# A change to a kernel

A Trainium2 kernel in Tile. Each change is traced through the code before it is run; then its result is given, and at the end why.

## The inputs

From the reference program:

~~~python
kernel_name = 'mk_gnn_ffn_d1_gnn_r8_b6500b'
def setup_inputs(seed: int=0):
    np.random.seed(seed)
    _w = jnp.asarray
    def _rec_inputs():
        import jax
        import jax.numpy as jnp
        _gk = jax.random.key(seed)
        x = -0.0002928 + 1 * jax.random.normal(jax.random.fold_in(_gk, 1), (2048, 256), jnp.float32)
        _s = jax.random.randint(jax.random.fold_in(_gk, 2), (32768,), 0, 2048, jnp.int32)
        _d = jax.random.randint(jax.random.fold_in(_gk, 3), (32768,), 0, 2048, jnp.int32)
        _loop = jnp.arange(2048, dtype=jnp.int32)
        src = jnp.concatenate([_s, _d, _loop])
        dst = jnp.concatenate([_d, _s, _loop])
        _o = jnp.argsort(dst, stable=True)
        src = src[_o]
        dst = dst[_o]
        edge_weight = 0.000469736 + 0.999927 * jax.random.normal(jax.random.fold_in(_gk, 12), (67584,), jnp.float32)
        node_vec1 = jax.random.uniform(jax.random.fold_in(_gk, 13), (2048, 1), jnp.float32, 0.0, 1)
        return (x, src, dst, edge_weight, node_vec1)
    x, src, dst, edge_weight, node_vec1 = _rec_inputs()
    def _L0_gnn_setup():
        import jax, jax.numpy as jnp
        import numpy as np
        IN_FEATURES = 2048
        OUT_FEATURES = 2048
        NNZ = 125000
        BATCH = 256
        key = jax.random.key(seed)
        k1, k2, k3 = jax.random.split(key, 3)
        x = jax.random.normal(k1, (IN_FEATURES, BATCH), dtype=jnp.float32)
        values = jax.random.normal(k2, (NNZ,), dtype=jnp.float32)
        indices = jax.random.randint(k3, (2, NNZ), 0, OUT_FEATURES, dtype=jnp.int64)
        bias = jnp.zeros((OUT_FEATURES, 1), dtype=jnp.float32)
        return {'x': x, 'values': values, 'indices': indices, 'bias': bias}
    _L0_gnn_all = _L0_gnn_setup()
    _L0_gnn_in = {k: v for k, v in _L0_gnn_all.items() if k in ()}
    del _L0_gnn_all
    def _L0_ffn_setup():
        import jax, jax.numpy as jnp
        import numpy as np
        TOP_K = 2
        LN_EPS = 1e-05
        key = jax.random.key(seed)
        ks = jax.random.split(key, 8)
        B, S, D, E, H = (16, 1024, 256, 8, 1024)
        x = jax.random.normal(ks[0], (B, S, D), dtype=jnp.float32)
        Wr = jax.random.normal(ks[1], (D, E), dtype=jnp.float32) * 0.1
        br = jnp.zeros((E,), dtype=jnp.float32)
        ln_g = jnp.ones((E, D), dtype=jnp.float32)
        ln_b = jnp.zeros((E, D), dtype=jnp.float32)
        W1 = jax.random.normal(ks[2], (E, D, H), dtype=jnp.float32) * (1.0 / np.sqrt(D))
        b1 = jnp.zeros((E, H), dtype=jnp.float32)
        W2 = jax.random.normal(ks[3], (E, H, D), dtype=jnp.float32) * (1.0 / np.sqrt(H))
        b2 = jnp.zeros((E, D), dtype=jnp.float32)
        return {'x': x, 'Wr': Wr, 'br': br, 'ln_g': ln_g, 'ln_b': ln_b, 'W1': W1, 'b1': b1, 'W2': W2, 'b2': b2}
    _L0_ffn_all = _L0_ffn_setup()
    _L0_ffn_in = {k: v for k, v in _L0_ffn_all.items() if k in ('Wr', 'br', 'ln_g', 'ln_b', 'W1', 'b1', 'W2', 'b2')}
    del _L0_ffn_all
    return {'x': x, 'src': src, 'dst': dst, 'edge_weight': edge_weight, 'node_vec1': node_vec1, 'L0_ffn_Wr': _L0_ffn_in['Wr'], 'L0_ffn_br': _L0_ffn_in['br'], 'L0_ffn_ln_g': _L0_ffn_in['ln_g'], 'L0_ffn_ln_b': _L0_ffn_in['ln_b'], 'L0_ffn_W1': _L0_ffn_in['W1'], 'L0_ffn_b1': _L0_ffn_in['b1'], 'L0_ffn_W2': _L0_ffn_in['W2'], 'L0_ffn_b2': _L0_ffn_in['b2']}
~~~

## The kernel

This version passes the check below. Parts that the changes do not touch are left out, as marked.

~~~python
from contextlib import ExitStack
from functools import partial
import concourse.bass as bass
import concourse.tile as tile
from concourse import mybir
from concourse._compat import with_exitstack
from concourse.bass import ds
from concourse.masks import make_identity
F32 = mybir.dt.float32
BF16 = mybir.dt.bfloat16
F16 = mybir.dt.float16
I32 = mybir.dt.int32
AF = mybir.ActivationFunctionType
OP = mybir.AluOpType
AX = mybir.AxisListType
PSUM = bass.MemoryType.PSUM
DRAM = bass.MemoryType.DRAM
WAITS = mybir.DependencyInfo(mybir.DependencyClass.Sync, mybir.DependencyReason.DATA)
P = 128
EPS = 1e-5
@with_exitstack
def kernel_body(
    ctx: ExitStack,
    tc: tile.TileContext,
    x: bass.AP,
    src: bass.AP,
    dst: bass.AP,
    edge_weight: bass.AP,
    node_vec1: bass.AP,
    Wr: bass.AP,
    br: bass.AP,
    ln_g: bass.AP,
    ln_b: bass.AP,
    W1: bass.AP,
    b1: bass.AP,
    W2: bass.AP,
    b2: bass.AP,
    out: bass.AP,
):
    nc = tc.nc
    N, D = x.shape
    NE, _, H = W1.shape
    E = src.shape[0]
    NB = N // P
    EJ = E // P
    KD = D // P
    KH = H // P
    GC = 2
    NG = N // GC
    GQ = NG // P
    RK = NB * GC
    GB = P // GC
# ... lines 53 to 58 stand in the diff
    NF = (2 * N // P + NE - 1) // TT
    NU = NF + NE
    DX = D + NE
    RW = D + 4
    AHEAD = 2
    EARLY = 3
    consts = ctx.enter_context(tc.tile_pool(name="consts", bufs=1))
    small = ctx.enter_context(tc.tile_pool(name="small", bufs=2))
# ... lines 67 to 107 stand in the diff
    nc.gpsimd.iota(tok1, pattern=[[P, NB], [0, 4]], base=1, channel_multiplier=1,
                   allow_small_or_imprecise_dtypes=True)
    spare_r = consts.tile([P, TT], F32, name="spare_r")
    nc.gpsimd.iota(spare_r, pattern=[[P, TT]], base=N, channel_multiplier=1,
                   allow_small_or_imprecise_dtypes=True)
    seen = consts.tile([P, NE], F32, name="seen")
    nc.gpsimd.iota(seen, pattern=[[NB, NE]], base=0, channel_multiplier=0,
                   allow_small_or_imprecise_dtypes=True)
    lists = consts.tile([P, P], F32, name="lists")
    slot_e = consts.tile([P, NU], F32, name="slot_e")
    tile_0 = consts.tile([P, TT, NU], F32, name="tile_0")
    slot_i = consts.tile([1, NU + 2], I32, name="slot_i")
    xr_d = dram.tile([N + TS, RW], F32, name="xr_d")
    y_d = dram.tile([N + TS, D], F32, name="y_d")
    cols_d = dram.tile([NE, P, KH + 2 * KD], F32, name="cols_d")
# ... lines 123 to 156 stand in the diff
        less = find.tile([P, GQ, P], F32, name="less")
        l = less[:, q0:q1, :]
        nc.vector.tensor_tensor(l, pf[:, None, :].to_broadcast([P, q1 - q0, P]),
                                col0[:, q0:q1, None].to_broadcast([P, q1 - q0, P]), OP.is_lt)
        nc.vector.tensor_reduce(blk[:, q0:q1], l, AX.X, OP.add)
        nc.vector.tensor_scalar(blk[:, q0:q1], blk[:, q0:q1], -1.0, 0.0, op0=OP.add, op1=OP.max)
        nc.vector.tensor_copy(blk_i[:, q0:q1], blk[:, q0:q1])
        nc.vector.tensor_scalar(mid[:, q0:q1], blk[:, q0:q1], float(EJ), EJ / 2, op0=OP.mult,
                                op1=OP.add)
    def get_run(q):
        runs[q] = find.tile([P, EJ], I32, name="run", bufs=3)
        nc.gpsimd.indirect_dma_start(
            out=runs[q],
            out_offset=None,
            in_=dst.rearrange("(p j) -> p j", p=P),
# ... lines 172 to 180 stand in the diff
        nc.vector.tensor_scalar(at_i[:, q:q + 1], a, float(E - P), None, op0=OP.min)
        wins[q] = []
        for name, t, dt in (("s", src, I32), ("d", dst, I32), ("w", edge_weight, F32)):
            w = find.tile([P, P], dt, name=f"win_{name}", bufs=3)
            nc.gpsimd.indirect_dma_start(
                out=w,
                out_offset=None,
                in_=one_d(t),
                in_offset=bass.IndirectOffsetOnAxis(ap=at_i[:, q:q + 1], axis=0),
            )
            wins[q].append(w)
    def block_stats(bn, mv, t, blocks):
        for b in blocks:
            nc.vector.bn_stats(bn[:, b, :], t[:, b, :D])
            nc.vector.bn_aggr(mv[:, b, :], bn[:, b, :])
    prep = pool("prep", 2)
    keys = pool("keys", 3)
    hotl = pool("hotl", 2)
    hotr = pool("hotr", 2)
    rowsp = pool("rowsp", 3)
    ps_k = pool("ps_k", 1, space=PSUM)
    ps_a = pool("ps_a", 3, space=PSUM)
    two = lambda t, g, n: t[:, g * GH:(g + 1) * GH, None, :].to_broadcast([P, GH, n // 2, 2])
# ... lines 204 to 256 stand in the diff
            ads[cb] = dram.tile([P, NB, P], F32, name="ad", bufs=CB)
        ad_v = ads[cb].rearrange("(m j) b r -> (j b) m r", m=GB // QP)
        ar = rowsp.tile([P, GH // QP, P], F32, name="ar")
        for m0 in range(0, GH // QP, 4):
            pa = ps_a.tile([P, 4, P], F32, name="pa")
            for m in range(4):
                for i in range(3):
                    for j in range(QP):
                        g = (m0 + m) * QP + j
                        nc.tensor.matmul(pa[j * RK:(j + 1) * RK, m, :], hr[:, g, i, :],
                                         hl[:, g, :], start=(i == 0), stop=(i == 2),
                                         tile_position=(0, j * RK))
            nc.scalar.copy(ar[:, m0:m0 + 4, :], pa)
        nc.sync.dma_start(ad_v[:, h * GH // QP:(h + 1) * GH // QP, :], ar)
        if h == 1:
            acs[cb] = (cols_0, cols_1)[cb // CB % 2].tile([P, NB, P], F32, name="ac")
            nc.sync.dma_start(acs[cb], ads[cb])
    def dense(g, b):
        pa = ps_s.tile([P, 2, 512], F32, name="py1")
        for i in range(2):
            for c in range(CB):
                nc.tensor.matmul(pa[:, i, :DX], acs[g * CB + c][:, b + i, :],
                                 xn_sb[:, g * CB + c, :], start=(c == 0), stop=(c == CB - 1))
        return b, pa
    def add(b, pa):
        nc.vector.tensor_add(acc[:, b:b + 2, :], acc[:, b:b + 2, :], pa[:, :, :DX])
    ads, acs = {}, {}
# ... lines 284 to 316 stand in the diff
            q = n // 4
# ... lines 318 to 335 stand in the diff
            make_cols(n, *hots.pop(n))
            g, k = divmod(n - 2 * CB - 1, 2 * CB)
            if g >= 0 and k < 2 * CB - 1:
# ... lines 339 to 347 stand in the diff
                nc.vector.reciprocal(rs, sd)
# ... lines 349 to 355 stand in the diff
                o = 0
                for rows in (b1_rows, g_rows, be_rows, nv_rows):
                    m = rows.shape[0]
                    nc.tensor.transpose(tr[:, o:o + m], rows, ident[:m, :m])
                    o += m
                for k in range(KD):
                    nc.tensor.matmul(tr[:, nt:nt + NE], ones, wr_sb[:, k, :], start=(k == 0),
                                     stop=(k == KD - 1))
                nc.scalar.copy(cols, tr[:, :nt])
                nv_c = cols[:, NE * (KH + 2 * KD):]
                by_e = consts.tile([P, NE, KH + 2 * KD], F32, name="by_e")
                o = 0
                for lo, m in ((0, KH), (KH, KD), (KH + KD, KD)):
                    nc.vector.tensor_copy(by_e[:, :, lo:lo + m],
                                          cols[:, o:o + NE * m].rearrange("p (e n) -> p e n", n=m))
                    o += NE * m
                nc.sync.dma_start(cols_d.rearrange("e p c -> p e c"), by_e)
                wc = consts.tile([P, KD, NE], F32, name="wc")
# ... lines 374 to 385 stand in the diff
                        nc.tensor.matmul(pl[:, 0, b * NE:(b + 1) * NE], xT[:, 2 * b + k, :],
# ... lines 387 to 394 stand in the diff
                    for k in range(KD):
                        nc.tensor.transpose(pt[:, 2 * b + k, :],
                                            xn_sb[:, b0 + b, k * P:(k + 1) * P], ident)
                xT = rowsp.tile([P, GH // QP, P], F32, name="ar")
                nc.scalar.copy(xT, pt)
            if 6 <= n < 10:
# ... lines 401 to 407 stand in the diff
                nc.vector.tensor_tensor(acc[:, :, D:], xn_sb[:, :, D:],
                                        sd[:, :, None].to_broadcast([P, NB, NE]), OP.mult)
                nc.sync.dma_start(xr_d[N:, :].rearrange("(t p) c -> p t c", p=P),
                                  none[:, None, :].to_broadcast([P, TT, RW]))
                nc.sync.dma_start(y_d[N:, :].rearrange("(t p) d -> p t d", p=P),
                                  none[:, None, :D].to_broadcast([P, TT, D]))
            if n == NH - 3:
                used = small.tile([P, 1], F32, name="used", bufs=1)
                nc.vector.tensor_reduce(used, used_q, AX.X, OP.add)
                used_i = small.tile([1, 1], I32, name="used_i", bufs=1)
                pu = ps_k.tile([P, 3, P], F32, name="pk")[:, 0, :1]
                nc.tensor.matmul(pu, ones, used, start=True, stop=True)
                nc.vector.tensor_copy(used_i, pu[0:1, :])
        for p in late:
            add(*p)
        late = []
    edges.close()
    _, (n_used,) = nc.values_load_multi_w_load_instructions(
        used_i, min_val=0, max_val=E,
        skip_runtime_bounds_check_because="a count of edges",
    )
    xn_d = dram.tile([N, DX], F32, name="xn_d")
    last_g = NB // CB - 1
    with tc.If(n_used < E):
        nc.sync.dma_start(xn_d.rearrange("(b p) d -> p b d", p=P), xn_sb)
        nc.sync.dma_start(acc[:, :, :D], xv)
        for b in range(NB):
            nc.vector.tensor_scalar(acc[:, b, :D], acc[:, b, :D], nv_c[:, b:b + 1], None,
                                    op0=OP.add)
        nc.vector.tensor_tensor(acc[:, :, D:], xn_sb[:, :, D:],
                                sd[:, :, None].to_broadcast([P, NB, NE]), OP.mult)
        for c in range(CB):
            nc.vector.memset(acs[last_g * CB + c], 0.0)
        by_tile = lambda t: t.rearrange("(t p o) -> t p o", p=P, o=1)
        with tc.tile_pool(name="any", bufs=2) as anyp, tc.tile_pool(
            name="ps_any", bufs=2, space=PSUM
        ) as ps_any:
            off = anyp.tile([P, NB], F32, name="off", bufs=1)
            nc.gpsimd.iota(off, pattern=[[-P, NB]], base=0, channel_multiplier=0,
                           allow_small_or_imprecise_dtypes=True)
            with tc.For_i(0, E // P, 1) as t:
                cells = []
                for name, a, dt in (("s_t", src, I32), ("d_t", dst, I32),
# ... lines 451 to 456 left out
                nc.gpsimd.indirect_dma_start(
# ... lines 458 to 460 left out
                    in_offset=bass.IndirectOffsetOnAxis(ap=d_t, axis=0),
# ... lines 462 to 464 left out
                s_b = anyp.tile([P, NB], F32, name="s_b")
                nc.vector.tensor_scalar(s_b, off, s_f, None, op0=OP.add)
                for b in range(NB):
                    hot = anyp.tile([P, P], F32, name="hot")
                    nc.vector.tensor_scalar(hot, iota_p, s_b[:, b:b + 1], w_t, op0=OP.is_equal,
                                            op1=OP.mult)
                    ps = ps_any.tile([P, DX], F32, name="ps")
                    nc.tensor.matmul(ps, hot, g, start=True, stop=True)
                    nc.vector.tensor_add(acc[:, b, :], acc[:, b, :], ps)
    right = lambda name, bufs, **k: ctx.enter_context(
        tc.tile_pool(name=name, bufs=bufs, side="right", reuse_waits="tile", **k))
    NA = 10
    wpool = right("wpool", 1)
    slotp = right("slot", 2)
    ps_x = ctx.enter_context(tc.tile_pool(name="ps_x", bufs=1, side="right", space=PSUM))
    ps_r = ctx.enter_context(tc.tile_pool(name="ps_r", bufs=1, side="right", space=PSUM))
    route_s = ctx.enter_context(ExitStack())
    route = route_s.enter_context(
        tc.tile_pool(name="route", bufs=2, side="right", reuse_waits="tile"))
    def new_set(pool, i, n=TT):
        return (
            pool.tile([P, n, RW], F32, name=f"xs{i}"),
            pool.tile([P, KD, H], F32, name=f"w1_{i}"),
            pool.tile([P, KH, D], F32, name=f"w2_{i}"),
            pool.tile([P, KH + 2 * KD], F32, name=f"ec{i}"),
            pool.tile([P, D], F32, name=f"b2_{i}"),
        )
    def new_head(pool, i, n=TT):
        return (
            pool.tile([P, KD, n * P], F32, name=f"xeT{i}"),
            pool.tile([P, n], F32, name=f"wt{i}"),
            pool.tile([P, n, D], F32, name=f"b2w{i}"),
        )
    class Slot:
# ... lines 499 to 505 stand in the diff
    for i in range(EARLY + NF):
        k = i - EARLY if i - EARLY < LAST else i - EARLY + 2
        if k < NF:
# ... lines 509 to 515 stand in the diff
        counts = ps_r.tile([P, 4, 16, NE], F32, name="counts")
        lists_0 = route.tile([P, P], F32, name="lists_0", bufs=1)
        squares = route.tile([P, NB], F32, name="squares", bufs=1)
        def square(b):
            sq = route.tile([P, D], F32, name="sq")
            nc.scalar.activation(sq, acc[:, b, :D], AF.Square, bias=less_m[:, b:b + 1], scale=1.0,
                                 accum_out=squares[:, b:b + 1])
        def batch(i, b, n):
            return {"i": i, "b": b, "n": n, "full": [P, n, NE]}
        def wide(s, t):
            return t[:, :, None].to_broadcast(s["full"])
        def roots(s):
            s["sd"] = sd2 = route.tile([P, 2, s["n"]], F32, name=f"sd2{s['i']}", bufs=1)
            sq = squares[:, s["b"]:s["b"] + s["n"]]
            nc.scalar.activation(sd2[:, 0, :], sq, AF.Sqrt, bias=eps_sb, scale=1.0 / D)
            nc.scalar.activation(sd2[:, 1, :], sq, AF.Sqrt, bias=eps2_sb, scale=(1.0 + EPS) / D)
        def scales(s):
            b0 = s["b"]
            s["r"] = r = route.tile([P, 2, s["n"]], F32, name=f"r{s['i']}", bufs=1)
            nc.vector.reciprocal(r, s["sd"])
            ms = route.tile([P, s["n"]], F32, name=f"ms{s['i']}", bufs=1)
            nc.vector.tensor_mul(ms, less_m[:, b0:b0 + s["n"]], r[:, 1, :])
            s["rec"] = rec = route.tile([P, s["n"], RW], F32, name=f"rec{s['i']}", bufs=1)
            for j in range(s["n"]):
                nc.scalar.activation(rec[:, j, :D], acc[:, b0 + j, :D], AF.Identity,
                                     bias=ms[:, j:j + 1], scale=r[:, 1, j:j + 1])
            nc.sync.dma_start(y_d[:N, :].rearrange("(b p) d -> p b d", p=P)[:, b0:b0 + s["n"], :],
                              acc[:, b0:b0 + s["n"], :D])
        def logits(s):
            s["z"] = z = route.tile(s["full"], F32, name=f"z{s['i']}", bufs=1)
            nc.vector.tensor_mul(z, acc[:, s["b"]:s["b"] + s["n"], D:], wide(s, s["r"][:, 0, :]))
            nc.vector.tensor_add(z, z, br_sb[:, None, :].to_broadcast(s["full"]))
            s["top"] = route.tile([P, 2, s["n"]], F32, name=f"top{s['i']}", bufs=1)
            s["hit"] = route.tile([P, s["n"], 2, NE], F32, name=f"hit{s['i']}", bufs=1)
        def best(s, i):
            top, hit, rec, z = s["top"], s["hit"], s["rec"], s["z"]
            io = iota_p[:, None, :NE].to_broadcast(s["full"])
# ... lines 553 to 555 left out
            nc.vector.scalar_tensor_tensor(other, other, float(NE), io, op0=OP.mult, op1=OP.add)
            nc.vector.tensor_reduce(rec[:, :, D + i], other, AX.X, OP.min)
            nc.vector.tensor_tensor(hit[:, :, i, :], io,
                                    rec[:, :, D + i:D + i + 1].to_broadcast(s["full"]), OP.is_equal)
            if i == 0:
                nc.vector.scalar_tensor_tensor(z, hit[:, :, 0, :], -3.0e38, z, op0=OP.mult,
                                               op1=OP.add)
        def count(s):
# ... lines 564 to 570 left out
            nc.vector.tensor_reduce(more, sel.rearrange("p b e -> p e b"), AX.X, OP.add)
# ... lines 572 to 574 left out
        def sum_counts(s):
# ... lines 576 to 578 left out
            nc.tensor.matmul(pc, ones_b, seen_b[:, None, :].to_broadcast(s["full"]), start=False,
# ... lines 580 to 584 left out
            nc.tensor.matmul(s["all"], ones_b, s["seen_t"], start=True, stop=True)
# ... lines 586 to 590 left out
        def set_shares(s):
            e, rec = s["odds"], s["rec"]
            both = route.tile([P, s["n"]], F32, name=f"both{s['i']}", bufs=1)
            nc.vector.tensor_scalar(both, e, 1.0, None, op0=OP.add)
            nc.vector.reciprocal(rec[:, :, D + 2], both)
            nc.vector.tensor_mul(rec[:, :, D + 3], e, rec[:, :, D + 2])
            nc.sync.dma_start(
                xr_d[:N, :].rearrange("(b p) c -> p b c", p=P)[:, s["b"]:s["b"] + s["n"], :], rec)
        def places(s):
            at_e = route.tile([P, s["n"], 2, NE], F32, name=f"at_e{s['i']}", bufs=1)
            nc.vector.tensor_tensor(at_e, s["hit"],
                                    s["pc"][:, :, None, :].to_broadcast([P, s["n"], 2, NE]), OP.mult)
            place = route.tile([P, s["n"] * 2], F32, name=f"place{s['i']}", bufs=1)
            nc.vector.tensor_reduce(place, at_e.rearrange("p b i e -> p (b i) e"), AX.X, OP.add)
            place_i = route.tile([P, s["n"] * 2], I32, name=f"place_i{s['i']}", bufs=1)
            nc.vector.tensor_copy(place_i, place)
            spots_i = route.tile([P, 2, s["n"] * 2], I32, name=f"spots_i{s['i']}", bufs=1)
            nc.vector.tensor_scalar(spots_i[:, 0], place_i, P - 1, None, op0=OP.bitwise_and)
            nc.vector.tensor_scalar(spots_i[:, 1], place_i, 7, None, op0=OP.arith_shift_right)
            s["spots"] = spots = route.tile([P, 2, s["n"] * 2, 2], F16, name=f"spots{s['i']}", bufs=1)
            nc.vector.tensor_copy(spots, spots_i[:, :, :, None].to_broadcast([P, 2, s["n"] * 2, 2]))
        def enlist(s):
# ... lines 613 to 615 left out
            each = iota_h[:, None, :].rearrange("p o (a t) -> p o a t", t=2).to_broadcast(hot)
            in_lo = route.tile([P, 2 * NA, P], F16, name="in_lo", bufs=1)[:, :n, :]
            nc.vector.tensor_tensor(split(in_lo), s["spots"][:, 0, :, None, :].to_broadcast(hot),
                                    each, OP.is_equal)
            in_hi = route.tile([P, 2 * NA, P], F16, name="in_hi", bufs=1)[:, :n, :]
            nc.vector.tensor_tensor(split(in_hi), s["spots"][:, 1, :, None, :].to_broadcast(hot),
                                    each, OP.is_equal)
            tk = tok1[:, s["b"]:s["b"] + s["n"], :].rearrange("p b (i t) -> p (b i) t", t=2)
            nc.vector.tensor_tensor(split(in_hi), split(in_hi), tk[:, :, None, :].to_broadcast(hot),
                                    OP.mult)
# ... lines 626 to 632 left out
        def choose(s):
            pos = route.tile([P, NA], F32, name="pos", bufs=1)
            nc.vector.scalar_tensor_tensor(pos, s["pc"][:, :, 0], 1.0, s["sel"][:, :, 0],
                                           op0=OP.add, op1=OP.mult)
            for h in range(2):
                j = slice(h * NA // 2, (h + 1) * NA // 2)
                n = [P, NA // 2, TS]
                nc.vector.tensor_tensor(chosen[:, j, :], pos[:, j, None].to_broadcast(n),
                                        place1[:, None, :].to_broadcast(n), OP.is_equal)
        def choose_rows(s):
            pt = ps_x.tile([P, KD, TS], F32, name="px")
            for j in range(NA):
                for k in range(KD):
                    nc.tensor.matmul(pt[:, k, :], s["rec"][:, j, k * P:(k + 1) * P],
                                     chosen[:, j, :], start=(j == 0 and k == 0),
                                     stop=(j == NA - 1 and k == KD - 1))
            return pt
        def early(ps):
            nc.vector.tensor_tensor(flags[:, 1:1 + EARLY], ps[:, :EARLY], enough[:, :EARLY],
                                    OP.is_ge)
            tk = route.tile([P, EARLY, TT], F32, name="tk_0", bufs=1)
            nc.vector.tensor_tensor(
                tk, listed[:, 0, :].rearrange("p (e t) -> p e t", e=NE)[:, :EARLY, :TT],
                flags[:, 1:1 + EARLY, None].to_broadcast([P, EARLY, TT]), OP.mult)
            to = route.tile([P, EARLY, TT], F32, name="to_0", bufs=1)
            nc.vector.scalar_tensor_tensor(to, tk, 0.5,
                                           spare_r[:, None, :].to_broadcast([P, EARLY, TT]),
                                           op0=OP.is_lt, op1=OP.mult)
            for u in (1, 0, 2):
                nc.vector.scalar_tensor_tensor(tos[whole[u].to], tk[:, u, :], -1.0, to[:, u, :],
                                               op0=OP.add, op1=OP.max)
                get_rows(whole[u], n=NA * P)
            nc.scalar.copy(lists_0, listed[:, 0, :])
        def slots(ps):
            small_t = lambda name, dt=F32: route.tile([P, NE], dt, name=name, bufs=1)
            flag = flags[:, 1:1 + NE]
            tiles_i = small_t("tiles_i", I32)
            nc.vector.tensor_tensor(tiles_i, ps, over, OP.add)
            nc.vector.tensor_scalar(tiles_i, tiles_i, 7, None, op0=OP.arith_shift_right)
            odd_i = small_t("odd_i", I32)
            nc.vector.tensor_scalar(odd_i, tiles_i, 1, None, op0=OP.bitwise_and)
            tiles = route.tile([P, NE + 1], F32, name="tiles", bufs=1)
# ... lines 675 to 679 left out
            nc.vector.scalar_tensor_tensor(n_of[:, 0, :], even, 0.5, flag, op0=OP.mult,
# ... lines 681 to 685 left out
            nc.vector.tensor_scalar(skip[:, 0, :], skip[:, 0, :], float(TT), float(NB),
                                    op0=OP.mult, op1=OP.add)
            nc.vector.tensor_sub(skip[:, 1, :NE - 1], tiles[:, 1:NE], tiles[:, :NE - 1])
            nc.vector.scalar_tensor_tensor(skip[:, 1, :NE - 1], skip[:, 1, :NE - 1], float(NB),
                                           n_of[:, 1, :NE - 1], op0=OP.add, op1=OP.subtract)
            past = route.tile([P, NU, NE - 1], F32, name="past", bufs=1)
            spans = ((0, slice(0, NF)), (1, slice(NF, NU)))
            for i, r in spans:
                n = [P, r.stop - r.start, NE - 1]
                nc.vector.tensor_tensor_scan(upto[:, i, :], ones[:, :NE], n_of[:, i, :], 0.0,
                                             op0=OP.mult, op1=OP.add)
                nc.vector.tensor_tensor(
                    past[:, r, :], iota_p[:, :n[1], None].to_broadcast(n),
                    upto[:, i, None, :NE - 1].to_broadcast(n), OP.is_ge)
            nc.vector.tensor_reduce(slot_e, past, AX.X, OP.add)
            nc.vector.tensor_copy(slot_i[:, :NU], slot_e[0:1, :])
            nc.vector.tensor_copy(slot_i[:, NU:], upto[0:1, :, NE - 1])
            for i, r in spans:
                n = [P, r.stop - r.start, NE - 1]
                nc.vector.tensor_tensor(past[:, r, :], past[:, r, :],
                                        skip[:, i, None, :NE - 1].to_broadcast(n), OP.mult)
            skipped = route.tile([P, NU], F32, name="skipped", bufs=1)
            nc.vector.tensor_reduce(skipped, past, AX.X, OP.add)
            nc.vector.scalar_tensor_tensor(skipped[:, :NF], flag[:, :1].to_broadcast([P, NF]),
                                           float(TT), skipped[:, :NF], op0=OP.mult, op1=OP.add)
            nc.vector.scalar_tensor_tensor(skipped[:, NF:], tiles[:, :1].to_broadcast([P, NE]),
                                           -1.0, skipped[:, NF:], op0=OP.add, op1=OP.add)
            nc.vector.tensor_tensor(tile_0, tile_0,
                                    skipped[:, None, :].to_broadcast([P, TT, NU]), OP.add)
        nc.gpsimd.iota(tile_0[:, :, :NF], pattern=[[1, TT], [TT, NF]], base=0,
                       channel_multiplier=0, allow_small_or_imprecise_dtypes=True)
        nc.gpsimd.iota(tile_0[:, :, NF:], pattern=[[1, TT], [1, NE]], base=0,
                       channel_multiplier=0, allow_small_or_imprecise_dtypes=True)
        over = route.tile([P, NE], F32, name="over", bufs=1)
        nc.gpsimd.iota(over, pattern=[[-N, NE]], base=P - 1, channel_multiplier=0,
                       allow_small_or_imprecise_dtypes=True)
        enough = route.tile([P, NE], F32, name="enough", bufs=1)
        nc.gpsimd.iota(enough, pattern=[[N, NE]], base=TS, channel_multiplier=0,
                       allow_small_or_imprecise_dtypes=True)
# ... lines 725 to 727 left out
        nc.gpsimd.iota(place1, pattern=[[1, TS]], base=1, channel_multiplier=0,
                       allow_small_or_imprecise_dtypes=True)
        chosen = route.tile([P, NA, TS], F32, name="chosen", bufs=1)
        def get_weights(s, e1, e2, e3, e4):
            xs, w1, w2, ec, b2r = sets[s.set]
# ... lines 733 to 746 left out
        def load_slot(s):
            e = ds(offs[s.i], 1)
            tk = slotp.tile([P, TT], F32, name="tk")
            for t in range(s.n):
                pick = slotp.tile([P, P], F32, name="pick", bufs=1)
                nc.vector.scalar_tensor_tensor(pick, iota_p, tile_0[:, t, s.i:s.i + 1], lists,
                                               op0=OP.is_equal, op1=OP.mult,
                                               accum_out=tk[:, t:t + 1])
# ... lines 755 to 777 left out
        def set_weights(s):
            xs, w1, w2, ec, b2r = sets[s.set]
# ... lines 780 to 788 left out
        def layer_1(s, between={}):
            xs, w1, w2, ec, b2r = sets[s.set]
            xeT = heads[s.head][0]
            hT = slotp.tile([P, KH, TS], F32, name="hT")
            for c in range(KH):
# ... lines 794 to 799 left out
                nc.scalar.activation(hT[:, c, :s.n * P], ph, AF.Gelu, bias=ec[:, c:c + 1],
                                     scale=1.0)
            return hT
        def layer_2(s, hT, put, between={}):
            w2 = sets[s.set][2]
# ... lines 805 to 808 left out
                py = ps_y.tile([P, D], F32, name="py")
# ... lines 810 to 899 left out
        _, offs = nc.values_load_multi_w_load_instructions(
# ... lines 901 to 908 left out
        more_w = ctx.enter_context(tc.tile_pool(name="more_w", bufs=1, reuse_waits="tile"))
# ... lines 910 to 918 left out
    _, (n_whole, n_half) = nc.values_load_multi_w_load_instructions(
        slot_i[0:1, NU:NU + 2], min_val=0, max_val=NF,
        skip_runtime_bounds_check_because="the sums of the experts' slots",
    )
    at = lambda ss, i: ss[i] if i < len(ss) else None
# ... lines 924 to 964 left out
~~~

## The check

Each version is built for the chip and then run in the instruction-level simulator with its race detector on. The run must end, and the outputs must be finite and agree with the reference within bounds. A version can fail by a data race, a semaphore race, a deadlock, NaN or inf, wrong values, a read of memory that it has not written, or a refusal by the build. The simulator fills memory that was never written with NaN and refuses most reads of bytes that still belong to an earlier tile. Tile gives a tile its slot at its first write; tiles of one tag take their slots in the order in which the code first writes them, while other ready work may be reordered; a deadlock over slots is found when the kernel is built.

## Change 1, to the kernel above

~~~diff
--- before.py
+++ after.py
@@ -53,6 +53,9 @@
     GH = GB // 2
     QP = P // RK
     CB = 4
+    STEP = E // NG
+    BACK = 4 * STEP
+    RUN_0 = 2 * BACK + P
     TS = 256
     TT = TS // P
     SURE = (2 * N // P - NE) // TT
@@ -67,41 +70,76 @@
     dram = ctx.enter_context(tc.tile_pool(name="dram", bufs=1, space=DRAM))
     gnn = ctx.enter_context(ExitStack())
     xpool = gnn.enter_context(tc.tile_pool(name="xpool", bufs=1))
-    first_i = xpool.tile([P, 1], I32, name="first_i")
-    nc.sync.dma_start(first_i, dst.rearrange("(p j) -> p j", p=P)[:, 0:1])
     acc = consts.tile([P, NB, DX], F32, name="acc")
     xv = x.rearrange("(b p) d -> p b d", p=P)
     xn_sb = xpool.tile([P, NB, DX], F32, name="xn_sb")
-    for q in range(4):
+    cols_1 = gnn.enter_context(tc.tile_pool(name="cols_1", bufs=CB))
+    ps_s = gnn.enter_context(tc.tile_pool(name="ps_s", bufs=2, space=PSUM))
+    edges = gnn.enter_context(ExitStack())
+    cols_0 = edges.enter_context(tc.tile_pool(name="cols_0", bufs=CB))
+    pool = lambda name, bufs, **k: edges.enter_context(tc.tile_pool(name=name, bufs=bufs, **k))
+    find = pool("find", 1)
+    eps_sb = consts.tile([P, 1], F32, name="eps_sb")
+    nc.vector.memset(eps_sb, EPS)
+    warm_s = small.tile([P, 1], F32, name="warm_s", bufs=1)
+    nc.scalar.activation(warm_s, eps_sb, AF.Sqrt)
+    run_0 = find.tile([P, RUN_0], I32, name="run_0")
+    part = lambda a, o, s, m, n: bass.AP(tensor=a.tensor, offset=a.offset + o, ap=[[s, m], [1, n]])
+    nf = BACK // STEP
+    nc.sync.dma_start(run_0[16:, :], part(dst, 16 * STEP - BACK, STEP, P - 16, RUN_0))
+    nc.scalar.dma_start(run_0[:nf, :], part(dst, 0, 0, nf, RUN_0))
+    nc.scalar.dma_start(run_0[nf:16, :], part(dst, 0, STEP, 16 - nf, RUN_0))
+    first_i = find.tile([P, 1], I32, name="first_i")
+    nc.sync.dma_start(first_i, dst.rearrange("(p j) -> p j", p=P)[:, 0:1])
+    wr_sb = consts.tile([P, KD, NE], F32, name="wr_sb")
+    nv_rows = small.tile([NB, P], F32, name="nv_rows", bufs=1)
+    b1_rows = small.tile([NE * KH, P], F32, name="b1_rows", bufs=1)
+    g_rows = small.tile([NE * KD, P], F32, name="g_rows", bufs=1)
+    be_rows = small.tile([NE * KD, P], F32, name="be_rows", bufs=1)
+    br_sb = consts.tile([P, NE], F32, name="br_sb")
+    def get_x(eng, q):
         s = slice(q * NB // 4, (q + 1) * NB // 4)
-        (nc.sync, nc.scalar)[q % 2].dma_start(acc[:, s, :D], xv[:, s, :])
-    nv_rows = small.tile([NB, P], F32, name="nv_rows", bufs=1)
+        eng.dma_start(acc[:, s, :D], xv[:, s, :])
+    get_x(nc.sync, 0)
+    get_x(nc.scalar, 1)
+    get_x(nc.sync, 2)
+    nc.sync.dma_start(wr_sb, Wr.rearrange("(k p) e -> p k e", p=P))
+    nc.sync.dma_start(b1_rows, b1.rearrange("e (c p) -> (e c) p", p=P))
+    get_x(nc.scalar, 3)
     nc.sync.dma_start(nv_rows, node_vec1.rearrange("(b p) o -> b (p o)", p=P))
-    b1_rows = small.tile([NE * KH, P], F32, name="b1_rows", bufs=1)
-    nc.sync.dma_start(b1_rows, b1.rearrange("e (c p) -> (e c) p", p=P))
-    g_rows = small.tile([NE * KD, P], F32, name="g_rows", bufs=1)
     nc.sync.dma_start(g_rows, ln_g.rearrange("e (k p) -> (e k) p", p=P))
-    be_rows = small.tile([NE * KD, P], F32, name="be_rows", bufs=1)
     nc.sync.dma_start(be_rows, ln_b.rearrange("e (k p) -> (e k) p", p=P))
-    wr_sb = consts.tile([P, KD, NE], F32, name="wr_sb")
-    nc.scalar.dma_start(wr_sb, Wr.rearrange("(k p) e -> p k e", p=P))
-    br_sb = consts.tile([P, NE], F32, name="br_sb")
-    nc.scalar.dma_start(br_sb, bass.AP(tensor=br.tensor, offset=br.offset, ap=[[0, P], [1, NE]]))
+    nc.sync.dma_start(br_sb, bass.AP(tensor=br.tensor, offset=br.offset, ap=[[0, P], [1, NE]]))
+    col0 = consts.tile([P, GQ], F32, name="col0")
+    nc.gpsimd.iota(col0, pattern=[[GC * P, GQ]], base=0, channel_multiplier=GC,
+                   allow_small_or_imprecise_dtypes=True)
+    mid = find.tile([P, GQ], F32, name="mid")
+    nc.gpsimd.iota(mid[:, 0:1], pattern=[[0, 1]], base=-BACK, channel_multiplier=STEP,
+                   allow_small_or_imprecise_dtypes=True)
+    iota_p = consts.tile([P, P], F32, name="iota_p")
+    nc.gpsimd.iota(iota_p, pattern=[[1, P]], base=0, channel_multiplier=0,
+                   allow_small_or_imprecise_dtypes=True)
     ident = consts.tile([P, P], F32, name="ident")
     make_identity(nc, ident)
+    colp = consts.tile([P, GQ], F32, name="colp")
+    nc.vector.tensor_scalar(colp, col0, 1.0, -0.5, op0=OP.mult, op1=OP.add)
+    nc.vector.tensor_scalar(mid[:, 0:1], mid[:, 0:1], 0.0, RUN_0 / 2, op0=OP.max, op1=OP.add)
+    col16 = consts.tile([P, GQ], F32, name="col16")
+    nc.vector.tensor_scalar(col16, col0, -float(NB), None, op0=OP.mult)
+    colm = consts.tile([P, GQ], F32, name="colm")
+    nc.vector.tensor_scalar(colm, col0, -1.0, -0.5, op0=OP.mult, op1=OP.add)
+    c15 = consts.tile([P, 1], F32, name="c15")
+    nc.vector.memset(c15, 1.5)
+    ones = consts.tile([P, P], F32, name="ones")
+    nc.vector.memset(ones, 1.0)
+    iota_b = consts.tile([P, P], BF16, name="iota_b")
+    nc.vector.tensor_copy(iota_b, iota_p)
     jp = consts.tile([P, P], I32, name="jp")
     nc.gpsimd.iota(jp, pattern=[[1, P]], base=0, channel_multiplier=-1)
     before = consts.tile([P, P], BF16, name="before")
     nc.vector.tensor_scalar(before, jp, 0.0, None, op0=OP.is_gt)
-    ones = consts.tile([P, P], F32, name="ones")
-    nc.vector.memset(ones, 1.0)
     ones_b = consts.tile([P, P], BF16, name="ones_b")
     nc.vector.memset(ones_b, 1.0)
-    iota_p = consts.tile([P, P], F32, name="iota_p")
-    nc.gpsimd.iota(iota_p, pattern=[[1, P]], base=0, channel_multiplier=0,
-                   allow_small_or_imprecise_dtypes=True)
-    eps_sb = consts.tile([P, 1], F32, name="eps_sb")
-    nc.vector.memset(eps_sb, EPS)
     eps2_sb = consts.tile([P, 1], F32, name="eps2_sb")
     nc.vector.memset(eps2_sb, EPS * EPS)
     tok1 = consts.tile([P, NB, 4], F16, name="tok1")
@@ -123,34 +161,14 @@
     none = consts.tile([P, RW], F32, name="none")
     nc.vector.memset(none, 0.0)
     nc.vector.memset(none[:, D:D + 2], -1.0)
-    iota_b = consts.tile([P, P], BF16, name="iota_b")
-    nc.vector.tensor_copy(iota_b, iota_p)
     iota_h = consts.tile([P, P], F16, name="iota_h")
     nc.vector.tensor_copy(iota_h, iota_p)
-    col0 = consts.tile([P, GQ], F32, name="col0")
-    nc.gpsimd.iota(col0, pattern=[[GC * P, GQ]], base=0, channel_multiplier=GC,
-                   allow_small_or_imprecise_dtypes=True)
-    col16 = consts.tile([P, GQ], F32, name="col16")
-    nc.vector.tensor_scalar(col16, col0, -float(NB), None, op0=OP.mult)
-    colm = consts.tile([P, GQ], F32, name="colm")
-    nc.vector.tensor_scalar(colm, col0, -1.0, -0.5, op0=OP.mult, op1=OP.add)
-    colp = consts.tile([P, GQ], F32, name="colp")
-    nc.vector.tensor_scalar(colp, col0, 1.0, -0.5, op0=OP.mult, op1=OP.add)
-    c15 = consts.tile([P, 1], F32, name="c15")
-    nc.vector.memset(c15, 1.5)
-    cols_1 = gnn.enter_context(tc.tile_pool(name="cols_1", bufs=CB))
-    ps_s = gnn.enter_context(tc.tile_pool(name="ps_s", bufs=2, space=PSUM))
-    edges = gnn.enter_context(ExitStack())
-    cols_0 = edges.enter_context(tc.tile_pool(name="cols_0", bufs=CB))
-    pool = lambda name, bufs, **k: edges.enter_context(tc.tile_pool(name=name, bufs=bufs, **k))
-    find = pool("find", 1)
     one_d = lambda t: t.rearrange("(e o) -> e o", o=1)
     wins = [None] * GQ
-    runs = [None] * GQ
+    runs = [run_0] + [None] * (GQ - 1)
     used_q = find.tile([P, GQ], F32, name="used_q")
     blk = find.tile([P, GQ], F32, name="blk")
     blk_i = find.tile([P, GQ], I32, name="blk_i")
-    mid = find.tile([P, GQ], F32, name="mid")
     at = find.tile([P, GQ], F32, name="at")
     at_i = find.tile([P, GQ], I32, name="at_i")
     def find_blocks(pf, q0, q1):
@@ -172,9 +190,9 @@
             in_offset=bass.IndirectOffsetOnAxis(ap=blk_i[:, q:q + 1], axis=0),
         )
     def count_before(q):
-        sign = find.tile([P, EJ], BF16, name="sign")
-        nc.scalar.activation(sign, runs[q], AF.Sign, bias=colp[:, q:q + 1], scale=-1.0,
-                             accum_out=at[:, q:q + 1])
+        sign = find.tile([P, RUN_0], BF16, name="sign")
+        nc.scalar.activation(sign[:, :runs[q].shape[1]], runs[q], AF.Sign, bias=colp[:, q:q + 1],
+                             scale=-1.0, accum_out=at[:, q:q + 1])
     def get_win(q):
         a = at[:, q:q + 1]
         nc.vector.scalar_tensor_tensor(a, a, 0.5, mid[:, q:q + 1], op0=OP.mult, op1=OP.add)
@@ -204,53 +222,75 @@
     pair = lambda n: iota_b[:, None, :n].rearrange("p o (n t) -> p o n t", t=2) \
                                         .to_broadcast([P, GH, n // 2, 2])
     parts = {}
+    def low_key(q):
+        b_i = prep.tile([P, P], I32, name="b_i")
+        nc.vector.tensor_scalar(b_i, wins[q][0], 7, None, op0=OP.arith_shift_right)
+        f = prep.tile([P, 2, P], F32, name="f")
+        nc.vector.scalar_tensor_tensor(f[:, 0, :], b_i, -float(P), wins[q][0], op0=OP.mult,
+                                       op1=OP.add)
+        return b_i, f
+    def high_key(q, b_i, f):
+        cl = prep.tile([P, P], F32, name="cl")
+        nc.scalar.activation(cl, wins[q][1], AF.Identity, bias=col16[:, q:q + 1],
+                             scale=float(NB))
+        nc.vector.tensor_tensor(f[:, 1, :], cl, b_i, OP.add)
     def keys_of(q):
-        s_i, d_i, _ = wins[q]
-        cl = prep.tile([P, P], F32, name="cl")
-        nc.scalar.activation(cl, d_i, AF.Identity, bias=col16[:, q:q + 1], scale=float(NB))
-        b_i = prep.tile([P, P], I32, name="b_i")
-        nc.vector.tensor_scalar(b_i, s_i, 7, None, op0=OP.arith_shift_right)
-        f = prep.tile([P, 2, P], F32, name="f")
-        nc.vector.scalar_tensor_tensor(f[:, 0, :], b_i, -float(P), s_i, op0=OP.mult, op1=OP.add)
-        nc.vector.tensor_tensor(f[:, 1, :], cl, b_i, OP.add)
+        b_i, f = low_key(q)
+        high_key(q, b_i, f)
         return f
-    def turn_keys(q, f):
-        pk = ps_k.tile([P, 3, P], F32, name="pk")
-        for i in range(2):
-            nc.tensor.transpose(pk[:, i, :], f[:, i, :], ident)
+    def turn_key(q, f, i):
+        if i == 0:
+            parts[q] = (keys.tile([P, 2, P, 2], BF16, name="k2"), None,
+                        ps_k.tile([P, 3, P], F32, name="pk"))
+        k2, _, pk = parts[q]
+        nc.tensor.transpose(pk[:, i, :], f[:, i, :], ident)
+        nc.scalar.copy(k2[:, i], pk[:, i, :, None].to_broadcast([P, P, 2]))
+    def turn_weights(q):
+        k2, _, pk = parts[q]
         nc.tensor.transpose(pk[:, 2, :], wins[q][2], ident)
         w2 = keys.tile([P, P, 3, 2], BF16, name="w2")
         nc.scalar.copy(w2[:, :, 0, :], pk[:, 2, :, None].to_broadcast([P, P, 2]))
-        k2 = keys.tile([P, 2, P, 2], BF16, name="k2")
-        for i in range(2):
-            nc.scalar.copy(k2[:, i], pk[:, i, :, None].to_broadcast([P, P, 2]))
         parts[q] = (k2, w2, pk[:, 2, :])
+    def count_own(q):
         own = prep.tile([P, P], F32, name="own")
         nc.scalar.activation(own, wins[q][1], AF.Abs, bias=colm[:, q:q + 1], scale=1.0)
         nc.scalar.activation(own, own, AF.Relu, bias=c15, scale=-1.0,
                              accum_out=used_q[:, q:q + 1])
+    def turn_keys(q, f):
+        turn_key(q, f, 0)
+        turn_key(q, f, 1)
+        turn_weights(q)
+        count_own(q)
     def next_part(q, i):
         k2, w2, rest = parts[q]
         r = prep.tile([P, P], F32, name=f"r{i}")
         nc.vector.tensor_tensor(r, rest, w2[:, :, i - 1, 0], OP.subtract)
         nc.scalar.copy(w2[:, :, i, :], r[:, :, None].to_broadcast([P, P, 2]))
         parts[q] = (k2, w2, r)
-    def make_hots(n):
-        k2, w2, _ = parts[n // 4]
-        g = n % 4
+    def make_hl(n):
+        k2, g = parts[n // 4][0], n % 4
         hl = hotl.tile([P, GH, P], BF16, name="hl")
         nc.vector.tensor_tensor(hl.rearrange("p g (n t) -> p g n t", t=2),
                                 two(k2[:, 0], g, P), pair(P), OP.is_equal)
+        return hl
+    def make_eq(n):
+        k2, g = parts[n // 4][0], n % 4
         eq = hotr.tile([P, GH, RK], BF16, name="eq")
         nc.vector.tensor_tensor(eq.rearrange("p g (n t) -> p g n t", t=2),
                                 two(k2[:, 1], g, RK), pair(RK), OP.is_equal)
+        return eq
+    def make_hr(n, eq):
+        w2, g = parts[n // 4][1], n % 4
         hr = hotr.tile([P, GH, 3, RK], BF16, name="hr")
         w = w2[:, g * GH:(g + 1) * GH].rearrange("p g i t -> p (g i) t")
         nc.vector.tensor_tensor(
             hr.rearrange("p g i (n t) -> p (g i) n t", t=2),
             eq[:, :, None, :].to_broadcast([P, GH, 3, RK]),
             w[:, :, None, :].to_broadcast([P, GH * 3, RK // 2, 2]), OP.mult)
-        return hl, hr
+        return hr
+    def make_hots(n):
+        hl = make_hl(n)
+        return hl, make_hr(n, make_eq(n))
     def make_cols(n, hl, hr):
         cb, h = n // 2, n % 2
         if h == 0:
@@ -284,33 +324,35 @@
     ET = mybir.EngineType
     ALL = {ET.DVE, ET.Pool, ET.PE, ET.Activation, ET.SP}
     with tc.manual_schedule(engines=ALL):
+        bn = small.tile([P, NB, 6], F32, name="bn", bufs=1)
+        mv = small.tile([P, NB, 2], F32, name="mv", bufs=1)
+        count_before(0)
+        get_win(0)
         first = find.tile([P, 1], F32, name="first")
         nc.vector.tensor_copy(first, first_i)
         diag = find.tile([P, P], F32, name="diag")
         nc.vector.tensor_scalar(diag, ident, first, None, op0=OP.mult)
         pf = ps_s.tile([P, 2, 512], F32, name="py1")[:, 0, :P]
         nc.tensor.matmul(pf, ones, diag, start=True, stop=True)
-        find_blocks(pf, 0, 1)
-        get_run(0)
         find_blocks(pf, 1, GQ)
         get_run(1)
-        bn = small.tile([P, NB, 6], F32, name="bn", bufs=1)
-        mv = small.tile([P, NB, 2], F32, name="mv", bufs=1)
-        block_stats(bn, mv, acc, range(0, 4))
-        count_before(0)
-        get_win(0)
-        block_stats(bn, mv, acc, range(4, 8))
-        count_before(1)
-        get_win(1)
         get_run(2)
         get_run(3)
-        block_stats(bn, mv, acc, range(8, 10))
-        turn_keys(0, keys_of(0))
-        f1 = keys_of(1)
+        b_i, f = low_key(0)
+        turn_key(0, f, 0)
+        block_stats(bn, mv, acc, range(0, 1))
+        high_key(0, b_i, f)
+        turn_key(0, f, 1)
+        hl = make_hl(0)
+        turn_weights(0)
         next_part(0, 1)
+        eq = make_eq(0)
         next_part(0, 2)
-        turn_keys(1, f1)
-        hots = {0: make_hots(0)}
+        block_stats(bn, mv, acc, range(1, 2))
+        hots = {0: (hl, make_hr(0, eq))}
+        count_before(1)
+        count_own(0)
+        get_win(1)
         late = []
         NH = 2 * NB
         for n in range(NH):
@@ -318,18 +360,27 @@
             if n + 1 < NH:
                 hots[n + 1] = make_hots(n + 1)
             f = None
+            if n == 1:
+                f = keys_of(1)
+                fq = 1
+            if n == 2:
+                next_part(1, 1)
+                next_part(1, 2)
             if n % 4 == 0 and q + 1 < GQ:
                 if q + 2 < GQ:
                     count_before(q + 2)
-                next_part(q + 1, 1)
+                if q:
+                    next_part(q + 1, 1)
             elif n % 4 == 1 and q + 1 < GQ:
                 if q + 2 < GQ:
                     get_win(q + 2)
                     if q + 4 < GQ:
                         get_run(q + 4)
-                next_part(q + 1, 2)
+                if q:
+                    next_part(q + 1, 2)
             elif n % 4 == 3 and q + 2 < GQ:
                 f = keys_of(q + 2)
+                fq = q + 2
             for p in late:
                 add(*p)
             late = []
@@ -339,9 +390,10 @@
                 for b in range(2 * k, 2 * k + (4 if k == 2 * CB - 2 else 2), 2):
                     late.append(dense(g, b))
             if f is not None:
-                turn_keys(q + 2, f)
-            if n == 0:
-                block_stats(bn, mv, acc, range(10, NB))
+                turn_keys(fq, f)
+            if n < 4:
+                block_stats(bn, mv, acc, range(max(4 * n, 2), 4 * n + 4))
+            if n == 3:
                 sd = small.tile([P, NB], F32, name="sd", bufs=1)
                 nc.scalar.activation(sd, mv[:, :, 1], AF.Sqrt, bias=eps_sb, scale=1.0)
                 rs = small.tile([P, NB], F32, name="rs", bufs=1)
@@ -349,7 +401,7 @@
                 shift = small.tile([P, NB], F32, name="shift", bufs=1)
                 nc.vector.scalar_tensor_tensor(shift, mv[:, :, 0], -1.0, rs, op0=OP.mult,
                                                op1=OP.mult)
-            if n == 1:
+            if n == 0:
                 tr = ps_k.tile([P, 3, P], F32, name="pk").rearrange("p a b -> p (a b)")
                 nt = NE * KH + 2 * NE * KD + NB
                 cols = consts.tile([P, nt], F32, name="cols")
@@ -374,12 +426,12 @@
                 nc.vector.scalar_tensor_tensor(
                     wc, tr[:, None, nt:nt + NE].to_broadcast([P, KD, NE]), -1.0 / D, wr_sb,
                     op0=OP.mult, op1=OP.add)
-            if 2 <= n < 6:
-                for b in range(4 * (n - 2), 4 * (n - 1)):
+            if 4 <= n < 8:
+                for b in range(4 * (n - 4), 4 * (n - 3)):
                     nc.scalar.activation(xn_sb[:, b, :D], acc[:, b, :D], AF.Identity,
                                          bias=shift[:, b:b + 1], scale=rs[:, b:b + 1])
-            if 4 <= n < 8:
-                b0 = 4 * (n - 4)
+            if 6 <= n < 10:
+                b0 = 4 * (n - 6)
                 pl = ps_s.tile([P, 2, 512], F32, name="py1")
                 for b in range(4):
                     for k in range(KD):
@@ -387,8 +439,8 @@
                                          wc[:, k, :], start=(k == 0), stop=(k == KD - 1))
                 nc.scalar.copy(xn_sb[:, b0:b0 + 4, D:],
                                pl[:, 0, :4 * NE].rearrange("p (b e) -> p b e", e=NE))
-            if 3 <= n < 7:
-                b0 = 4 * (n - 3)
+            if 5 <= n < 9:
+                b0 = 4 * (n - 5)
                 pt = ps_s.tile([P, 2, 512], F32, name="py1").rearrange("p a (b r) -> p (a b) r",
                                                                        r=P)
                 for b in range(4):
@@ -401,7 +453,7 @@
                 for b in range(4 * (n - 6), 4 * (n - 5)):
                     nc.scalar.activation(acc[:, b, :D], acc[:, b, :D], AF.Identity,
                                          bias=nv_c[:, b:b + 1], scale=1.0)
-            if n == 8:
+            if n == 9:
                 less_m = small.tile([P, NB], F32, name="less_m", bufs=1)
                 nc.vector.scalar_tensor_tensor(less_m, mv[:, :, 0], -1.0, nv_c, op0=OP.mult,
                                                op1=OP.subtract)
@@ -499,7 +551,7 @@
         def __init__(self, i, n, set_, to, head_, early=False):
             self.i, self.n, self.set, self.to, self.head, self.early = i, n, set_, to, head_, early
     sets = [new_set(wpool, i) for i in range(AHEAD + 1)]
-    tos = [wpool.tile([P, TT], I32, name=f"to_i{i}") for i in range(AHEAD + 7)]
+    tos = [wpool.tile([P, TT], I32, name=f"to_i{i}") for i in range(AHEAD + 8)]
     heads = [new_head(wpool, i) for i in range(2)]
     LAST = SURE - EARLY - 2
     whole = []
@@ -509,7 +561,7 @@
             whole.append(Slot(k if i >= EARLY else i, TT, i % len(sets), i % (AHEAD + 2), i % 2,
                               i < EARLY))
     finals = [Slot(LAST + i, TT, 3 + i, AHEAD + 2 + i, 2 + i) for i in range(2)]
-    halves = [Slot(NF + i, 1, 5 + i if i < 2 else (i - 2) % 3, AHEAD + 4 + i % 3, 4 + i % 2)
+    halves = [Slot(NF + i, 1, 5 + i if i < 2 else (i - 2) % 3, AHEAD + 4 + i % 4, 4 + i % 2)
               for i in range(NE)]
     with tc.manual_schedule(engines=ALL - {ET.Pool}):
         listed = ps_r.tile([P, 2, P], F32, name="listed")
~~~

### Trace

1. The diff, hunk by hunk.
 - Constants: `STEP`, `BACK`, `RUN_0`.
 - Setup: pools opened earlier; `first_i` moves from `xpool` to `find`; new `run_0` [P, RUN_0] filled by three DMAs; new `warm_s`; loads of `acc` and the small weights reordered; column 0 of `mid` is made by iota; constants are reordered.
 - `runs[0] = run_0`; `sign` widens to RUN_0.
 - `keys_of`, `turn_keys` and `make_hots` split into helpers (`pk`, `k2`, `w2`, `hl`, `eq`, `hr`).
 - Prologue under `manual_schedule` reordered; `find_blocks(pf, 0, 1)` and `get_run(0)` dropped.
 - Loop: q=1 keys at n=1 and n=2; stats spread over n=0..3; `tr` at n=0; norm, transpose, logits at n=4..7, 5..8, 6..9; `less_m` block at n=9.
 - `tos` has one more tile; `halves` index it by `i % 4`.

2. Numbers: N=2048, D=256, NE=8, E=67584, NB=16, EJ=528, GC=2, NG=1024, GQ=8, GH=32, CB=4, NH=32. So STEP=66, BACK=264, RUN_0=656, nf=4.

3. Are all 128 rows of `run_0` written, and inside `dst`? `run_0[:nf, :]` covers rows 0..3 from element 0 with step 0. `run_0[nf:16, :]` covers rows 4..15, starting at 66*(p-4). `run_0[16:, :]` starts at 16*66-264=792 and steps 66, again 66p-264. The last row starts at 792+111*66=8118 and ends at 8774, below 67584. The step 0 is on the source, and the Trainium skill's DMA page allows a source to repeat; each destination element is named once.

4. Does `mid[:, 0:1]` match those starts? The iota gives 66p-264, and `op0=OP.max` with 0.0 then adding 328 gives start+RUN_0/2. `count_before(0)` sums sign(col0-0.5-d), which is never zero at integer d, so the sum is even. `get_win` forms 0.5*sum+start+328, which is start plus the number of smaller entries, an integer. `find_blocks(pf, 1, GQ)` later writes only columns 1..7, so column 0 survives.

5. Is 656 wide enough? Column 2p begins near 66p. At p=127 there are 254 nodes of about 33 edges, with a standard deviation near 84, so the low bound 264 lies about three deviations away; the high side has 392. If a row did miss, its position would be wrong and, where owned edges then fell outside the window, `count_own` would count fewer edges, since it counts only the two owned columns. `with tc.If(n_used < E):` then recomputes from all edges. A missed window alone therefore does not give wrong output.

6. Does anything still need the dropped block 0? `blk_i[:, 0:1]` was read only by `get_run(0)`, which is gone. `less[:, 1:8, :]` is still written before it is reduced. `runs[0].shape[1]` is 656 and the others 528, so `sign[:, :runs[q].shape[1]]` matches the input each time, and `sign` is [P, RUN_0].

7. Tag `run`, bufs=3: first writes go 1, 2, 3, then 4 at n=1. Run 1 is last read by `count_before(1)` in the prologue. Run 5 at n=5 takes the slot of run 2, read at n=0. No cycle. Tag `win_s`, bufs=3: windows 0, 1 in the prologue, 2 at n=1, 3 at n=5. Window 0's last reader is `count_own(0)`, before the loop. Free in time.

8. Tag `pk` has one slot, and `manual_schedule(engines=ALL)` keeps the written order, so this is the likeliest place for a deadlock. Order of first writes: q=0 in `turn_key(0, f, 0)`, last read in `next_part(0, 1)` in the prologue; `tr` at n=0, last read by `wc` in that block; q=1 in `turn_keys(fq, f)` at n=1, last read in `next_part(1, 1)` at n=2; q=2 at n=3, read at n=4. For the last, q=7 is turned at n=23 and read at n=24, and `pu` follows at n=29. Every release precedes the next first write in program order on each engine. Closed.

9. Same bank inside `turn_key`: PE writes `pk[:, 1, :]` while ACT may read `pk[:, 0, :]`. Could that collide? Tile orders same-bank accesses of two engines within a tensor. The next transpose clears written bits in the bank, but the PSUM page says bits, not data, are cleared, and nothing accumulates onto an earlier part. Part 2 is written last and read by `next_part`. Closed.

10. Are helper values ready? `make_hl(0)` reads `k2[:, 0]` after `turn_key(0, f, 0)`; `make_eq(0)` reads `k2[:, 1]` after `turn_key(0, f, 1)`; `make_hr(0, eq)` reads all three parts of `w2`, after `turn_weights(0)` and both `next_part(0, ...)`. For q=1, `make_hots(4)` runs at n=3; keys come at n=1 and parts 1 and 2 at n=2. The `if q:` guards stop duplicates at n=0 and n=1. At n=3 `fq = 2`, then n=4 and n=5 use q+1=2. No gap. `k2` of q=3 (n=7) reuses the slot of q=0, last read by `make_hots(3)` at n=2.

11. Stats: the prologue does blocks 0 and 1; n=0 gives 2..3, n=1 4..7, n=2 8..11, n=3 12..15, and `sd` follows at n==3. All of `mv` is written. `rs` is first read by `shift` at n=3, and `shift` at n=4. `get_x` writes all four quarters of `acc[:, :, :D]`.

12. `acc` is overwritten in place by the `nv_c` add at n=6..9 (blocks 0..3 at n=6). Those blocks were normalised into `xn_sb` at n=4; the last, 12..15, at n=7 against n=9. `nv_c` exists from n=0. Good.

13. Transpose at n=5 takes blocks 0..3, ready from n=4; `xT` of n=5 is read by the logits at n=6, placed before the new `xT`. The last logits at n=9 use the `xT` of n=8. The `n == 9` block reads all of `xn_sb[:, :, D:]` after that iteration's logits copy, as it stands lower in the body.

14. First `dense` is at n-9=0, so n=9, reading `xn_sb` blocks 0..3 with logits done at n=6. Its `add` is at n=10, after `acc[:, :, D:]` is set at n=9. Is `py1` (bufs=2) at n=9 a trap? `dense` holds one slot until n=10 and `pl` takes the other, freed by `nc.scalar.copy`. At n=10 `add` precedes the next `dense`. No cycle. At n=15 two dense tiles fill both slots, but no `pl` or `pt` remains.

15. Prologue order: DVE's `get_win(0)` waits on ACT's `count_before(0)`, which waits on `run_0`'s DMAs issued ahead of the block. `first`, `diag`, `pf` follow on DVE and PE with no dependence back. No cycle.

16. `warm_s` reads `eps_sb` after its memset, and its output is unread. It passes no bias; bias is optional for an activation. `tos`: indices 6+i%4 reach 9, and there are AHEAD+8=10 tiles. Extra space is about 2.9 KB in `find` and 32 bytes each in `small` and `wpool`; printed edge-phase tiles come to roughly 186 KB against about 208 KB.

17. Weighing: no fault was met. The riskiest new access is the single `pk` slot now shared by `tr` at n=0 and q=1 at n=1; it is closed by `next_part(0, 1)` in the prologue and `next_part(1, 1)` at n=2. The next is `run_0`'s clipped range, closed by the `n_used < E` branch. The forecast is a pass.

Verdict before the run: it passes the check (chance of passing: 86 in 100).

### Result

The version passed the check. It also gave the right result on a Trainium2 chip.

## Why change 1 passed

A near version deadlocked:

~~~text
DeadlockException: Deadlock detected!
Tile pk_547 (needed by I-549, InstMatmult from kernel.py::411) is waiting for a slot of tag 'pk' (without tag= or offset=, a tile's tag is its name) of pool 'ps_k' (bufs=1); all of that tag's slots are held by pk_528.
If the tiles on a line above must be live at the same time, raise bufs= for their tag or give some of them another tag.
  line 1013, in kernel: with tile.TileContext(nc) as tc:
~~~

From that version to this one:

~~~diff
--- before.py
+++ after.py
@@ -402,5 +402,5 @@
                 nc.vector.scalar_tensor_tensor(shift, mv[:, :, 0], -1.0, rs, op0=OP.mult,
                                                op1=OP.mult)
-            if n == 1:
+            if n == 0:
                 tr = ps_k.tile([P, 3, P], F32, name="pk").rearrange("p a b -> p (a b)")
                 nt = NE * KH + 2 * NE * KD + NB
@@ -454,5 +454,5 @@
                     nc.scalar.activation(acc[:, b, :D], acc[:, b, :D], AF.Identity,
                                          bias=nv_c[:, b:b + 1], scale=1.0)
-            if n == 10:
+            if n == 9:
                 less_m = small.tile([P, NB], F32, name="less_m", bufs=1)
                 nc.vector.scalar_tensor_tensor(less_m, mv[:, :, 0], -1.0, nv_c, op0=OP.mult,
~~~

The tightest resource is tag `pk`, which the message reports as `bufs=1`, inside `manual_schedule(engines=ALL)`. At n=0 the `tr` tile is safe: q=0's `pk` was last read by `next_part(0, 1)` in the prologue, and `tr` is itself finished with the `wc` operation before `turn_keys(1, f)` writes the next `pk` at n=1.

The near version has `if n == 1:`. There `turn_keys(fq, f)` with `fq = 1` stands earlier in the same iteration and takes the slot (likely `pk_528`). Its last reader, `next_part(1, 1)`, comes only at n=2. The `tr` transposes (likely the `InstMatmult` that needs `pk_547`) therefore wait on a VectorE read. In written order that read follows the VectorE `by_e` copies and `wc` of n=1, which need `tr`. That is the cycle the build reports, so nothing reached a chip.

The rule, from the code and the message: with one slot under a fixed order, the last read of the old tile must not stand, on its engine, behind work that needs the next tile. `if n == 0:` keeps that.

The trace in hindsight. The forecast was right. Step 8 decided it by ordering every `pk` write and last read, and step 17 named the same access.

Step 10 is false in "The `if q:` guards stop duplicates": at q=0 they stop `next_part(1, ...)` from looking up `parts[1]`, which `turn_key(1, f, 0)` first creates late in n=1, after both calls would have run.

Step 16's "roughly 186 KB" counts the printed edge-phase tiles. The pass settles that the space fits, and that steps 7, 14 and 15 hide no build deadlock. It does not show whether the `n_used < E` branch of step 5 was taken.

To carry over. When work that uses a one-slot tag is moved between iterations of a manually ordered loop, list that tag's first writes and last reads in written order. Confirm each tile's last read comes before the next tile's first write.
